# A change to a kernel

A Trainium2 kernel in raw Bass. Each change is traced through the code before it is run; then its result is given, and at the end why.

## The inputs

From the reference program:

~~~python
kernel_name = 'mk_xattn_ffn_d4_seqx_r8_0bc476'
~~~

The reference program's inputs, by name, type and shape:

~~~text
x: float32 [8, 128, 512]
ctx_4096: float32 [8, 128, 512]
mask_BxSxS2_bk0: bool [8, 128, 128]
mask_Bx1x4096_ff1: float32 [8, 1, 512]
mask_1x1xSxS2_ff0: float32 [1, 1, 128, 128]
L0_xattn_position_bias: float32 [32, 128, 128]
L0_xattn_ln_weight: float32 [512]
L0_xattn_w_q: float32 [4096, 512]
L0_xattn_w_k: float32 [4096, 512]
L0_xattn_w_v: float32 [4096, 512]
L0_xattn_w_out: float32 [512, 4096]
L0_ffn_w1: float32 [1376, 512]
L0_ffn_w3: float32 [1376, 512]
L0_ffn_w2: float32 [512, 1376]
L0_ffn_lora_A1: float32 [16, 512]
L0_ffn_lora_B1: float32 [1376, 16]
L0_ffn_lora_A3: float32 [16, 512]
L0_ffn_lora_B3: float32 [1376, 16]
L0_ffn_lora_A2: float32 [16, 1376]
L0_ffn_lora_B2: float32 [512, 16]
L1_xattn_Wq: float32 [64, 128]
L1_xattn_bq: float32 [64]
L1_xattn_Wk: float32 [64, 128]
L1_xattn_bk: float32 [64]
L1_xattn_Wv: float32 [64, 128]
L1_xattn_bv: float32 [64]
L1_xattn_Wo: float32 [128, 64]
L1_xattn_bo: float32 [128]
L1_ffn_c1_w: float32 [16, 512]
L1_ffn_c2_w: float32 [1792, 16]
L1_ffn_w1: float32 [1792, 512]
L1_ffn_w2t: float32 [1792, 512]
L2_xattn_Wq: float32 [4096, 512]
L2_xattn_Wk: float32 [1024, 512]
L2_xattn_Wv: float32 [1024, 512]
L2_xattn_Wo: float32 [512, 4096]
L2_xattn_q_norm_w: float32 [128]
L2_xattn_k_norm_w: float32 [128]
L2_ffn_W_base: float32 [512, 512]
L2_ffn_b_base: float32 [512]
L2_ffn_W_router: float32 [8, 512]
L2_ffn_A: float32 [8, 16, 512]
L2_ffn_B: float32 [8, 512, 16]
L3_xattn_Wq: float32 [512, 4096]
L3_xattn_bq: float32 [4096]
L3_xattn_Wkv: float32 [512, 2048]
L3_xattn_bkv: float32 [2048]
L3_xattn_Wo: float32 [4096, 512]
L3_xattn_bo: float32 [512]
L3_ffn_inter_w: float32 [512, 2048]
L3_ffn_inter_b: float32 [2048]
L3_ffn_output_w: float32 [2048, 512]
L3_ffn_output_b: float32 [512]
~~~

## The kernel

This version passes the check below. Parts that the changes do not touch are left out, as marked.

~~~python
from contextlib import ExitStack
import numpy as np
import concourse.bass as bass
from concourse import mybir
F32 = mybir.dt.float32
F32R = mybir.dt.float32r
I32 = mybir.dt.int32
U8 = mybir.dt.uint8
ALU = mybir.AluOpType
ACT = mybir.ActivationFunctionType
AX = mybir.AxisListType
P = 128
B = 8
S = 128
D = 512
DC = D // P
T = B * S
HALF = T // 2
# ... lines 19 to 31 left out
C_ZERO = 264
# ... lines 33 to 39 left out
def wait(engine, semaphore, value):
    if isinstance(value, int) and value <= 0:
        return
    engine.wait_ge(semaphore, value)
# ... lines 44 to 46 left out
        self.before = before
        self.after = dict(before)
# ... lines 49 to 52 left out
    def wait(self, engine, name, n):
        if isinstance(n, int) and n <= 0:
            return
        engine.wait_ge(self.semaphores[name], n + self.before.get(name, 0))
class Attention:
    def __init__(self, layer, stage, semaphores, before):
# ... lines 59 to 62 left out
        self.normed = layer == 2
        self.first = self.OWN_FIRST if self.own_kv else self.SHARED_FIRST
# ... lines 65 to 74 left out
        totals = dict(split=self.tiles * NG, high_w=self.tiles * NG, sfull=units, rowmax=units if layer == 3 else 0, negmax=units,
                      exps=units, rinv=units, pready=units, tfull=turns, tfree=turns, pv=units, high=units,
# ... lines 77 to 97 left out
    def block(self, n):
        return [t for t in self.order if not (isinstance(n, int) and n == NG - 1 and t[1])]
    def place(self, g, j, what):
# ... lines 101 to 103 left out
        at = self.block(g - ahead if isinstance(g, int) else None).index((what, ahead, j))
        return self.tiles, len(self.first) + at - self.tiles * ahead
    def tile(self, g, j, what):
        per, at = self.place(g, j, what)
        return per * g + at
    def slot(self, g, j, what):
        per, at = self.place(g, j, what)
        return at % self.ring
    def landing(self, g, j, what):
        per, at = self.place(g, j, what)
# ... lines 114 to 127 left out
    def turn(self, g, j, what):
        last = isinstance(g, int) and g == NG - 1
        if self.own_kv:
            order = ["T0", "T1"]
            at = 2 * j
        elif self.normed:
            order = ["T0", "T1"] if j < 2 or last else ["T0", "T1", "B0", "B1"] if j == 2 else ["T0", "T1", "V0", "V1"]
            at = 2 * j if j < 3 or last else 8
        else:
            order = ["T0", "T1", "V0", "V1"]
            at = 2 * j
# ... lines 139 to 141 left out
class FeedForward:
    def __init__(self, name, stage, kind, chunks, semaphores, before, small=(), row=None):
# ... lines 144 to 152 left out
        totals = dict(split=nt, high_w=nt, pre_landed=16 * pre, pre_split=2 * pre, small_landed=16 * len(small),
                      sfull=silu + pick, tfull=pick, made=halves, high=halves, low=halves, outfull=outs, added=outs,
# ... lines 155 to 157 left out
        for i in range(2):
            totals["pfull", i] = n + pre
            totals["pfree", i] = (n + pre) * (kind != "gelu")
# ... lines 161 to 164 left out
    NAMES = ("split high_w pre_landed pre_split small_landed sfull tfull made high low outfull added lowfull low2 "
             "low2_low low_low a_high a_split bmax equal weighed fmax picked").split() + [
# ... lines 167 to 169 left out
    def out_batches(self, g, j):
        if isinstance(g, int) and g == 0 and j < 2:
            return []
        if self.kind == "pick":
            return list(range(BH)) if j % 2 == 0 else list(range(BH, B))
        return list(range(B)) if j % 2 == 0 else []
# ... lines 176 to 183 stand in the diff
            found[n, i] = sem(f"L1_{n}{i}")
    return found
def mixture(sem):
    names = ("a_landed w_landed b_landed a_split w_split a_high w_high full copied route routed expd weighted "
             "turned high outfull added").split()
    return {n: sem(f"M2_{n}") for n in names}
def build(nc, ins, out):
    with ExitStack() as ctx:
        def sb(name, shape, dt=F32):
            return ctx.enter_context(nc.sbuf_tensor(name, shape, dt))
        def bank(name):
            return ctx.enter_context(nc.psum_tensor(name, [P, 512], F32))
        def sem(name):
# ... lines 197 to 203 stand in the diff
            pass
        acts = sb("acts", [P, 4, 2, T], F32R)
        w_in = sb("w_in", [P, 2, 2, D], F32R)
        w_kv = sb("w_kv", [P, 2, 2, D], F32R)
        w_out = sb("w_out", [P, 4, 2, D], F32R)
        sq = sb("sq", [P, T])
        ring = sb("ring", [P, 6, D])
        big = sb("big", [P, 4, T])
# ... lines 212 to 215 left out
        ptbuf = sb("ptbuf", [P, 2, 512])
        mask_bytes = sb("mask_bytes", [P, T // 4], I32)
        maskadd = sb("maskadd", [P, B, S])
        biasbuf = sb("biasbuf", [P, 2, S])
        brow = sb("brow", [P, D])
# ... lines 221 to 236 left out
        rowmax = sb("rowmax", [P, 2, 8])
# ... lines 238 to 242 left out
        with nc.sbuf_tensor("tail1", [P, T], F32) as tail1:
            pass
        low_in = sb("low_in", [P, T], F32R)
        with nc.sbuf_tensor("factors1", [P, 22 * P], F32) as factors1:
            pass
        low_b = sb("low_b", [P, 2, 11 * P], F32R)
        with nc.sbuf_tensor("w_kv2", [P, 2, 2, D], F32R) as w_kv2:
            pass
        with nc.sbuf_tensor("low_a2", [P, 11 * 96], F32R) as low_a2, nc.sbuf_tensor("low_b2", [96, D], F32R) as low_b2:
# ... lines 252 to 260 left out
        turn = bank("turn")
        heado = bank("heado")
        outp = [bank(f"outp{i}") for i in range(2)]
# ... lines 264 to 272 left out
        ln_stats, ln_moments, ln_shifted, ln_newton, ln_rstd, ln_normed, ln_full, ln_high, ln_low, ln_rms, ln_act_normed, ln_kept = (
            sem(f"ln_{n}") for n in "stats moments shifted newton rstd normed full high low rms act_normed kept".split())
# ... lines 275 to 284 left out
        F0 = FeedForward("F0", 1, "silu", 11, ffn_sems, {}, small=[(a2_raw, ins["F0_a2"]), (b2_raw, ins["F0_b2"])])
# ... lines 286 to 290 left out
        F3 = FeedForward("F3", 7, "gelu", 16, ffn_sems, F1.events.after, row=2)
# ... lines 292 to 299 left out
        F0.before, F1.before, LA[2].before, F3.before = (last_uses(A) for A in (LA[0], F0, F1, LA[3]))
# ... lines 301 to 312 left out
        def pe_project_fresh(pe, n, w, slot, half, last=True):
# ... lines 314 to 348 left out
        normed = [tbuf[:, 0, :], tbuf[:, 1, :], pbuf[:, 0, :], pbuf[:, 1, :]]
# ... lines 350 to 362 left out
        def dve_ln_rstd(dve, n, half, arg=None, work=None):
            cols = slice(half * BH, half * BH + BH)
# ... lines 365 to 436 left out
        def take_low_part(dve, A, half):
            A.events.wait(dve, ("pfree", half), 1)
            cols = slice(half * HALF, (half + 1) * HALF)
# ... lines 440 to 448 left out
                F3.events.wait(pe, "split", F3.tile(0, 0, 0) + 1)
# ... lines 450 to 482 left out
        def act_tail(act, n, wait_added, first=0):
# ... lines 484 to 547 left out
                m.wait(sp, "split", A.tile(g, j, what) - (A.ring - 1))
# ... lines 549 to 564 left out
        def attention_pool(pool, A):
            m = A.events
            def split(g, j, what, dst, slot):
                n = A.tile(g, j, what)
                r = A.slot(g, j, what)
                if not (A.own_kv and isinstance(g, int) and g == 0 and (what, 0, j) in A.first[:3]):
                    m.wait(pool, ("landed", r), 16 * A.landing(g, j, what))
                    pool.tensor_tensor(dst[:, slot, 0, :], ring[:, r, :], zeros512, ALU.add).then_inc(m["high_w"], 1)
                m.wait(pool, "high_w", n + 1)
                pool.tensor_tensor(dst[:, slot, 1, :], ring[:, r, :], dst[:, slot, 0, :].bitcast(F32),
                                   ALU.subtract).then_inc(m["split"], 1)
# ... lines 576 to 661 left out
        def pending(A, g, j):
            if isinstance(g, int) and g == 0 and j < 2:
                return g, 0, [[]] * 5
            at = (g, 0) if j >= 2 else (g - 1, 1)
# ... lines 666 to 675 left out
            m.wait(pe, "split", A.tile(g, j + 1, "v") + 1)
# ... lines 677 to 693 left out
            m.wait(pe, "split", A.tile(g, j, what) + 1)
# ... lines 695 to 745 left out
                    m.wait(pe, "split", A.tile(g, 2 * pair + 1, "o") + 1)
# ... lines 747 to 839 left out
                    m.wait(pe, "split", A.tile(NG - 1, 3, "o") + 1)
# ... lines 841 to 883 left out
        def attention_act(act, A):
# ... lines 885 to 895 left out
            def exps(g, j, half):
# ... lines 897 to 982 left out
        def attention_dve(dve, A):
# ... lines 984 to 1011 left out
                dve.tensor_reduce(rowmax[:, half, 0:BH], src, AX.X, ALU.max).then_inc(m["rowmax"], 1)
# ... lines 1013 to 1015 left out
            def normalise(g, j, half):
                u = 2 * (GH * g + j) + half
                m.wait(dve, "exps", u + 1)
                dve.reciprocal(rinv[:, half, 0:BH], rowsum[:, half, 0:BH]).then_inc(m["rinv"], 1)
                m.wait(dve, "rinv", u + 1)
                if A.layer == 0:
                    dve.tensor_tensor(rinv[:, half, 0:BH], rinv[:, half, 0:BH], live[:, half * BH:(half + 1) * BH],
                                      ALU.mult).then_inc(m["rlive"], 1)
                    m.wait(dve, "rlive", u + 1)
                pb = probs[j % 2][:, half, :].rearrange("p (b k) -> p b k", b=BH)
                dve.tensor_tensor(pb, pb, rinv[:, half, 0:BH].unsqueeze(2).broadcast_to([P, BH, S]), ALU.mult)\
                   .then_inc(m["pready"], 1)
# ... lines 1028 to 1037 left out
            def norm_keys(g, j, g2, half):
                cols = slice(half * HALF, (half + 1) * HALF)
# ... lines 1040 to 1051 left out
                dve.tensor_tensor(x[:, b, :], x[:, b, :], outp[b % 2][:, :], ALU.add).then_inc(m["added"], 1)
            def low_part(g, j, half):
                m.wait(dve, "high", 2 * (GH * g + j) + half + 1)
                cols = slice(half * HALF, (half + 1) * HALF)
# ... lines 1056 to 1182 left out
        def ffn_pool_first(pool, A):
# ... lines 1184 to 1192 left out
            if A.kind == "silu":
                m.wait(pool, "small_landed", 32)
                a2 = low_a2[:, :].rearrange("p (c k r) -> p c k r", c=11, k=6)
                for k in range(6):
                    one = pool.tensor_tensor(a2[:, :, k, :], a2_raw.rearrange("p (c r) -> p c r", c=11),
# ... lines 1198 to 1201 left out
                for k in (1, 3, 5):
                    one = pool.tensor_tensor(a2[:, :, k, :], a2_raw.rearrange("p (c r) -> p c r", c=11),
# ... lines 1204 to 1223 left out
        def ffn_pe(pe, A):
# ... lines 1225 to 1242 left out
                        m.wait(pe, "split", A.out_tile(p, slots))
# ... lines 1244 to 1247 left out
                    m.wait(pe, "split", A.out_tile(p, slots))
# ... lines 1249 to 1261 left out
            def chunks(g, js):
                for j in js:
                    c = GH * g + j
                    first = isinstance(c, int) and c == 0
# ... lines 1266 to 1276 left out
                    m.wait(pe, "split", A.tile(g, j, 0) + 1)
# ... lines 1278 to 1295 left out
                        m.wait(pe, "split", A.tile(g, j, 1) + 1)
# ... lines 1297 to 1393 left out
        def ffn_dve(dve, A):
# ... lines 1395 to 1401 left out
                dve.tensor_tensor(x[:, b, :], x[:, b, :], outp[b % 2][:, :], ALU.add).then_inc(m["added"], 1)
            def low_part(c, j, half):
                m.wait(dve, "high", 2 * c + half + 1)
                cols = slice(half * HALF, (half + 1) * HALF)
                dve.tensor_tensor(acts[:, j, 1, cols], pbuf[:, half, :], acts[:, j, 0, cols].bitcast(F32), ALU.subtract)\
                   .then_inc(m["low"], 1)
            def pick(c):
                blocks = lambda ap: ap.rearrange("p (k i) -> p k i", i=32)
                spread = lambda ap: ap.unsqueeze(2).broadcast_to([P, 16, 32])
                for half in range(2):
                    u = 2 * c + half
                    m.wait(dve, "sfull", u + 1)
                    dve.tensor_reduce(blockmax[:, half, :], blocks(score[half][:, :]), AX.X, ALU.max).then_inc(m["bmax"], 1)
                    m.wait(dve, "bmax", u + 1)
                    m.wait(dve, "tfull", u - 1)
                    dve.tensor_tensor(blocks(ptbuf[:, half, :]), blocks(score[half][:, :]), spread(blockmax[:, half, :]),
                                      ALU.is_equal).then_inc(m["equal"], 1)
                for half in range(2):
                    u = 2 * c + half
                    m.wait(dve, "weighed", u + 1)
                    dve.tensor_reduce(firstmax[:, half, :], blocks(ptbuf[:, half, :]), AX.X, ALU.max).then_inc(m["fmax"], 1)
# ... lines 1423 to 1425 left out
            def chunks(g, js):
                for j in js:
                    c = GH * g + j
                    first = isinstance(c, int) and c == 0
                    adds = A.out_batches(g, j)
                    p = 2 * g + (0 if j >= 2 else -1)
                    if A.kind == "silu":
                        for half in range(2):
                            u = 2 * c + half
                            m.wait(dve, "sfull", u + 1)
                            m.wait(dve, ("pfree", half), c + 2)
                            m.wait(dve, "low", u - 1)
                            dve.tensor_tensor(pbuf[:, half, :], score[half][:, :], tbuf[:, half, :], ALU.mult)\
                               .then_inc(m["made"], 1)
                    if A.kind == "pick":
# ... lines 1441 to 1443 left out
                        for half in range(2):
                            u = 2 * c + half
                            m.wait(dve, "tfull", u + 1)
                            m.wait(dve, ("pfree", half), c + 2)
                            m.wait(dve, "low", u - 1)
                            dve.tensor_tensor(pbuf[:, half, :], ln_banks[half][:, :], tbuf[:, half, :], ALU.mult)\
                               .then_inc(m["made"], 1)
# ... lines 1451 to 1464 left out
            for half in range(2 if A.kind == "silu" else 0):
                m.wait(dve, "low2", half + 1)
                cols = slice(half * HALF, (half + 1) * HALF)
# ... lines 1468 to 1470 left out
            def last_add(b):
                add(p, b, summed=A is not F3)
                m.wait(dve, "added", B * p + b + 1)
            if A.kind == "silu":
                dve.wait_ge(L1["all_landed"], 16)
                dve.tensor_scalar(dead1, mask1, 0.0, None, ALU.is_le).then_inc(L1["dead_made"], 1)
# ... lines 1477 to 1480 left out
        def row_sp(sp, n, name):
            wait(sp, row_added, B * n)
            if n == 0:
                sp.wait_ge(L1["v_made"], B)
                sp.wait_ge(L1["out_full"], B)
            sp.dma_start(brow[:, :], ins[name].partition_broadcast(P)).then_inc(row_landed, 16)
# ... lines 1487 to 1491 left out
        PATCH = D // P
        H1, DH1 = 8, 8
        E1 = H1 * DH1
        UNITS = 2 * PATCH
        STACK, ROWS = 96, 98
        xn1 = [sq[:, i * D:(i + 1) * D] for i in range(2)]
        l1w = biasbuf[:, :, :].rearrange("p a n -> p (a n)")
        wv1, wo1 = l1w[:, 0:E1], l1w[0:E1 + 1, E1:E1 + P]
        wq3 = mask_bytes[:, 0:2 * STACK].bitcast(F32)
        bq3, bk3 = l1w[:, E1 + P:E1 + P + 2], vecs[:, V_BK1:V_BK1 + 2]
        v1 = spread1[:, :].rearrange("p (k n e) -> p k n e", k=2, n=PATCH)
        kstk = spare[:, :].bitcast(F32R).rearrange("p (k s n) -> p k s n", k=2, s=2)
        qstk = stacks1[:, 0:4 * D].rearrange("p (k s n) -> p k s n", k=2, s=2)
        kbd = stacks1[:, 4 * D:12 * D].rearrange("p (u n) -> p u n", u=UNITS)
        kraw1 = maskadd[:, :, :].rearrange("p b n -> p (b n)").rearrange("p (s n) -> p s n", s=2)
        live1 = brow[0:STACK, :]
# ... lines 1508 to 1525 stand in the diff
            sp.dma_start(brow[:, 0:2 * E1], ins["L1_w"][:, 0:2 * E1]).then_inc(m["w_landed"], 16)
            sp.dma_start(l1w[:, 0:E1 + P], ins["L1_w"][:, 2 * E1:3 * E1 + P]).then_inc(m["w_landed"], 16)
            F0.events.wait(sp, "split", 3 * F0.chunks)
            sp.dma_start(mask1, ins["mask1"]).then_inc(m["all_landed"], 16)
            def mask_row(b, rows):
                return ins["mask1"][b:b + 1].rearrange("a n -> (a n)").partition_broadcast(rows)
            def tail(b):
                sp.dma_start(tail_mask[b], mask_row(b, E1)).then_inc(m["tail_landed", b // 6], 16)
            def rows(b):
                sp.wait_ge(m["dead_made"], 1)
                if b == 0:
                    F0.events.wait(sp, "outfull", B * ((F0.chunks + 1) // 2))
                wait(sp, m["blocked"], UNITS * (b - 1))
                for s in range(2):
                    for r in range(2):
                        sp.dma_start(krows[r:r + 1, b % 2, s, :], dead1[b:b + 1, :]).then_inc(m["rows_landed", b % 2], 16)
            for b in range(B):
                wait(sp, m["v_full"], b - 1)
                sp.dma_start(ring[:, b % 2, :], ins["ctx_tok"][b:b + 1].rearrange("a p n -> (a p) n"))\
                  .then_inc(m["ctx_landed", b % 2], 16)
                wait(sp, m["live_made"], b - 1)
# ... lines 1547 to 1552 stand in the diff
                    for c in range(B):
                        tail(c)
                    for dst, src in F1.small:
                        sp.dma_start(dst, src).then_inc(F1.events["small_landed"], 16)
                if b > 1:
                    rows(b - 1)
            sp.wait_ge(m["v_full"], B)
            rows(B - 1)
            sp.wait_ge(m["live_made"], B)
        def l1_pool(pool):
            m = L1
# ... lines 1564 to 1575 stand in the diff
                pool.tensor_scalar(live1, ring[0:STACK, 2 + b % 2, :], 0.0, None, ALU.is_gt).then_inc(m["live_made"], 1)
                pool.wait_ge(m["live_made"], b + 1)
            def low_of_factors(n):
                F1.events.wait(pool, "a_high", n + 1)
                cols = slice(7 * P * n, 7 * P * (n + 1))
                pool.tensor_tensor(low_c2[32:64, cols], c2_raw[32:64, cols],
# ... lines 1582 to 1584 left out
            pool.wait_ge(m["w_made"], 3)
            mask_keys(0)
            F0.events.wait(pool, "outfull", B * ((F0.chunks + 1) // 2))
            for b in range(B):
                wait(pool, m["blocked"], UNITS * b)
                for s in range(2):
                    pool.wait_ge(m["k_high"], 2 * b + s + 1)
                    pool.tensor_tensor(kstk[32:64, b % 2, s, :], kraw1[32:64, s, :], kstk[32:64, b % 2, s, :].bitcast(F32),
                                       ALU.subtract).then_inc(m["k_low"], 1)
                pool.wait_ge(m["k_low"], 2 * b + 2)
# ... lines 1595 to 1599 left out
                for u in range(UNITS):
# ... lines 1601 to 1603 left out
                    wait(pool, m["sfull"], UNITS * (b - 1) + u + 1)
                    pool.tensor_tensor(kbd[0:ROWS, u, :].rearrange("p (h j) -> p h j", h=4),
                                       kstk[0:ROWS, b % 2, s, n * P:(n + 1) * P].bitcast(F32).unsqueeze(1)
                                       .broadcast_to([ROWS, 4, P]), heads, ALU.mult).then_inc(m["blocked"], 1)
        def l1_pool_tail(pool):
            m = L1
            pool.wait_ge(m["mask_row_landed"], 16)
            pool.wait_ge(m["tail_landed", 0], 96)
            pool.wait_ge(m["tail_landed", 1], 32)
            for b in range(B):
                pool.wait_ge(m["gelu"], b + 1)
                pool.tensor_tensor(o1[b], o1[b], tail_mask[b], ALU.mult).then_inc(m["weighed"], 1)
        def l1_pe(pe):
            m = L1
            pe.wait_ge(m["w_landed"], 32)
            pe.wait_ge(m["w_made"], 3)
            def project_k(b, s):
                pe.wait_ge(m["normed"], b + 1)
                if s == 0:
                    wait(pe, m["v_made"], b)
                else:
                    wait(pe, m["q_low"], 2 * b)
                pe.matmul(proj[s][0:STACK, :], wk3[:, s * STACK:(s + 1) * STACK], xn1[b % 2], start=True, stop=True)\
                  .then_inc(m["k_full"], 1)
            def project_q(b, s):
                pe.wait_ge(m["k_masked"], 2 * b + s + 1)
                pe.matmul(proj[s][0:STACK, :], wq3[:, s * STACK:(s + 1) * STACK], xn1[b % 2], start=True, stop=True)\
                  .then_inc(m["q_full"], 1)
            def project_v(b):
                pe.wait_ge(m["ctx_landed", b % 2], 16 * (b // 2 + 1))
                pe.wait_ge(m["q_low"], 2 * b + 1)
                for n in range(PATCH):
                    mm = pe.matmul(proj[0][:, n * E1:(n + 1) * E1], ring[:, b % 2, n * P:(n + 1) * P], wv1, start=True, stop=True)
                mm.then_inc(m["v_full"], 1)
            def scores(u):
                b, n, s = u // UNITS, u % UNITS // 2, u % 2
                pe.wait_ge(m["blocked"], u + 1)
                pe.wait_ge(m["q_low"], 2 * b + s + 1)
                wait(pe, m["exps"], u - 1)
                pe.matmul(score[s][:, :], qstk[0:ROWS, b % 2, s, n * P:(n + 1) * P], kbd[0:ROWS, u % UNITS, :],
                          start=True, stop=True).then_inc(m["sfull"], 1)
            def turn_probabilities(u):
                s = u % 2
                pe.wait_ge(m["exps"], u + 1)
                wait(pe, m["tfree", s], u // 2)
                for h in range(4):
                    mm = pe.transpose(turn1[s][:, h * P:(h + 1) * P], pbuf[:, s, h * P:(h + 1) * P], ident)
# ... lines 1651 to 1669 stand in the diff
                if i < 2:
                    project_k(b + 1, i)
                elif i < 4:
                    project_q(b + 1, i - 2)
                elif i == 5:
                    project_v(b + 1)
            for s in range(2):
                project_k(0, s)
# ... lines 1678 to 1685 stand in the diff
                if u >= 2:
# ... lines 1687 to 1700 stand in the diff
                  .then_inc(m["out_full"], 1)
            pe_tail(pe, 3, out_product)
        def l1_act(act):
            m = L1
            act.wait_ge(m["w_landed"], 32)
            act.activation(bq3[0:STACK, :], vecs[0:STACK, V_BQ1:V_BQ1 + 2], ACT.Copy, scale=float(DH1) ** -0.5)\
               .then_inc(m["w_made"], 1)
            for dst, at, scale in ((wq3, 0, float(DH1) ** -0.5), (wk3[:, :], E1, 1.0)):
                act.activation(dst.rearrange("p (s r e) -> p s r e", s=2, r=3),
                               brow[:, at:at + E1].rearrange("p (s e) -> p s e", s=2).unsqueeze(2).broadcast_to([P, 2, 3, 32]),
                               ACT.Copy, scale=scale).then_inc(m["w_made"], 1)
            act.wait_ge(m["w_made"], 3)
            def deviations(b):
                F0.events.wait(act, "added", B * ((F0.chunks - 1) // 2) + b + 1)
                act_ln_deviations(act, 2, b)
            def high_of_keys(b, s):
                act.wait_ge(m["k_masked"], 2 * b + s + 1)
                wait(act, m["blocked"], UNITS * (b - 1))
                act.activation(kstk[0:STACK, b % 2, s, :], kraw1[0:STACK, s, :], ACT.Copy).then_inc(m["k_high"], 1)
            def high_of_queries(b, s):
                act.wait_ge(m["q_full"], 2 * b + s + 1)
                wait(act, m["sfull"], UNITS * (b - 1))
                act.activation(qstk[0:STACK, b % 2, s, :], proj[s][0:STACK, :], ACT.Identity, bias=bq3[0:STACK, s:s + 1])\
                   .then_inc(m["q_high"], 1)
            def exps(u):
                s = u % 2
                act.wait_ge(m["rowmax"], u + 1)
                wait(act, m["tfull"], u - 1)
# ... lines 1729 to 1731 left out
                a.then_inc(m["exps"], 1)
            def take_turned(u):
                act.wait_ge(m["tfull"], u + 1)
                wait(act, m["av"], u - 1)
                act.activation(ptbuf[:, 0, :], turn1[0][:, :], ACT.Copy).then_inc(m["tfree", 0], 1)
            def round_factors(n):
                F1.events.wait(act, "small_landed", 16)
                if n < 2:
                    cols = slice(7 * P * n, 7 * P * (n + 1))
                    act.activation(c2_rounded if n == 0 else c2_second, c2_raw[32:64, cols], ACT.Copy)\
                       .then_inc(F1.events["a_high"], 1)
# ... lines 1743 to 1748 stand in the diff
                    round_factors(i - 5)
                if i in (1, 2):
# ... lines 1751 to 1762 stand in the diff
                high_of_queries(0, s)
            for b in range(BH + 2, B):
                deviations(b)
            act.wait_ge(ln_moments, 8 * 2 + B)
            for u in range(UNITS * B):
                exps(u)
                if u >= 2 and u % 2 == 0:
# ... lines 1770 to 1777 stand in the diff
            act_tail(act, 3, lambda b: act.wait_ge(m["added"], b + 1))
        def l1_dve(dve, add_of):
            m = L1
            def norm(b):
                wait(dve, m["q_full"], 2 * b - 2)
                dve.wait_ge(ln_rms, centred(2, b // BH))
                dve.tensor_scalar(xn1[b % 2], x[:, b, :], rstd[:, b:b + 1], recentre[:, b:b + 1], ALU.mult, ALU.add)\
                   .then_inc(m["normed"], 1)
            def take_keys(b, s):
                dve.wait_ge(m["k_full"], 2 * b + s + 1)
                dve.wait_ge(m["live_made"], b + 1)
                wait(dve, m["k_low"], 2 * (b - 1) + s + 1)
                dve.scalar_tensor_tensor(kraw1[0:STACK, s, :], proj[s][0:STACK, :], bk3[0:STACK, s:s + 1], live1, ALU.add,
                                         ALU.mult).then_inc(m["k_masked"], 1)
            def low_of_queries(b, s):
                dve.wait_ge(m["q_high"], 2 * b + s + 1)
                dve.scalar_tensor_tensor(qstk[64:STACK, b % 2, s, :], proj[s][64:STACK, :], bq3[64:STACK, s:s + 1],
# ... lines 1795 to 1801 stand in the diff
                dve.tensor_copy(most, made[:, :, 0:H1 // 2 - 1, :])
                dve.tensor_copy(rest, made[:, :, H1 // 2 - 1, :]).then_inc(m["v_made"], 1)
            def maxima(u):
                s = u % 2
                dve.wait_ge(m["sfull"], u + 1)
                wait(dve, m["exps"], u - 1)
                dve.tensor_reduce(negmax[:, s, 0:4], score[s][:, :].rearrange("p (h j) -> p h j", h=4), AX.X, ALU.max,
                                  negate=True).then_inc(m["rowmax"], 1)
            def take_turned(u):
# ... lines 1811 to 1828 stand in the diff
                        take_keys(b + 1, i)
                    elif i in (4, 5):
                        low_of_queries(b + 1, i - 4)
                    elif i == 6:
# ... lines 1833 to 1849 stand in the diff
            norm(0)
            norm(1)
            for s in range(2):
                take_keys(0, s)
            add_of(BH + 2)
# ... lines 1855 to 1858 left out
            for u in range(UNITS * B):
                maxima(u)
                if u >= 2 and u % 2:
                    take_turned(u - 2)
                extras(u // UNITS, u % UNITS)
# ... lines 1864 to 1874 stand in the diff
                dve.wait_ge(m["added"], b + 1)
            dve_tail(dve, 3, add)
        EXPERTS, RANK = 8, 16
        ER = EXPERTS * RANK
        HL = ER + EXPERTS
# ... lines 1880 to 1883 left out
        def m2_sp(sp):
            m = M2
            LA[2].events.wait(sp, "split", LA[2].tiles * NG)
            sp.dma_start(ring[:, 0:4, 0:HL], ins["M2_a"]).then_inc(m["a_landed"], 16)
            sp.dma_start(ring[:, 5, :], ins["M2_b"]).then_inc(m["b_landed"], 16)
            row_sp(sp, 0, "M2_bias")
            sp.wait_ge(m["a_split"], 1)
            sp.dma_start(ring[:, 0:4, :], ins["M2_w"]).then_inc(m["w_landed"], 16)
        def m2_pool(pool):
# ... lines 1893 to 1896 left out
            zeros = consts[:, C_ZERO:C_ZERO + 1].unsqueeze(2)
            pool.tensor_tensor(w_low[:, :, 0, :], raw, zeros.broadcast_to([P, 4, HL]), ALU.add).then_inc(m["a_high"], 1)
# ... lines 1899 to 1902 left out
            pool.wait_ge(m["w_landed"], 16)
# ... lines 1904 to 1908 left out
        def m2_pe(pe):
# ... lines 1910 to 1918 left out
            def base(b):
                wait(pe, m["added"], b - 1)
# ... lines 1921 to 1939 left out
        def m2_act(act):
# ... lines 1941 to 1943 left out
            for b in range(B):
                act.wait_ge(m["turned"], b + 1)
                wait(act, m["outfull"], b - 1)
                act.activation(ptbuf[:, b % 2, 0:P], proj[b % 2][:, 0:P], ACT.Copy).then_inc(m["high"], 1)
                if 2 <= b < BH + 3:
                    act.wait_ge(m["added"], b - 1)
                    act_ln_deviations(act, 6, b - 2)
            act_tail(act, 6, lambda b: act.wait_ge(m["added"], b + 1), first=BH + 1)
        def m2_dve(dve):
# ... lines 1953 to 1958 left out
            wide = [t.rearrange("p (b e f) -> p b e f", b=B, e=EXPERTS) for t in (tbuf[:, 0, :], tbuf[:, 1, :])]
            mine = logits.unsqueeze(3).broadcast_to([P, B, EXPERTS, EXPERTS])
            other = logits.unsqueeze(2).broadcast_to([P, B, EXPERTS, EXPERTS])
            dve.tensor_tensor(wide[0], other, mine, ALU.is_gt).then_inc(m["route"], 1)
            dve.tensor_tensor(wide[1], other, mine, ALU.is_equal).then_inc(m["route"], 1)
            dve.wait_ge(m["route"], 2)
            less = consts[:, C_LESS:C_LESS + 64].unsqueeze(1).broadcast_to([P, B, 64])
            dve.tensor_tensor(tbuf[:, 1, :].rearrange("p (b n) -> p b n", b=B), tbuf[:, 1, :].rearrange("p (b n) -> p b n", b=B),
                              less, ALU.mult).then_inc(m["route"], 1)
            dve.wait_ge(m["route"], 3)
            dve.tensor_tensor(tbuf[:, 0, :], tbuf[:, 0, :], tbuf[:, 1, :], ALU.add).then_inc(m["route"], 1)
            dve.tensor_reduce(rowmax[:, 0, :], logits, AX.X, ALU.max).then_inc(m["route"], 1)
# ... lines 1971 to 1973 left out
            dve.tensor_reduce(rt[0], wide[0], AX.X, ALU.add).then_inc(m["route"], 1)
# ... lines 1975 to 2135 left out
        block = ctx.enter_context(nc.Block())
# ... lines 2137 to 2141 left out
            LA[0].events.wait(sp, "split", LA[0].tiles * NG)
# ... lines 2143 to 2154 left out
            LA[3].events.wait(sp, "split", LA[3].tiles * NG)
# ... lines 2156 to 2226 left out
def layout(inputs):
# ... lines 2228 to 2239 left out
    for at, name in ((V_BQ1, "bq"), (V_BK1, "bk")):
        for s in range(2):
            vecs[:96, at + s] = np.tile(i[f"L1_xattn_{name}"][32 * s:32 * s + 32], 3)
# ... lines 2243 to 2247 left out
    a["L0_wv"] = i["L0_xattn_w_v"].reshape(NH // 2, 2 * P, 2, 2, P).transpose(0, 2, 4, 3, 1).reshape(NH, P, D)
    a["L0_wo"] = i["L0_xattn_w_out"].T.reshape(NH, P, D)
    a["L2_wq"], a["L2_wk"], a["L2_wv"] = (tiles(i[f"L2_xattn_W{n}"]) for n in "qkv")
    a["L2_wo"] = i["L2_xattn_Wo"].T.reshape(NH, P, D)
    a["L3_wq"] = tiles(i["L3_xattn_Wq"].T)
    a["L3_wk"] = tiles(i["L3_xattn_Wkv"][:, :1024].T)
    a["L3_wv"] = tiles(i["L3_xattn_Wkv"][:, 1024:].T)
    a["L3_wo"] = i["L3_xattn_Wo"].reshape(NH, P, D)
# ... lines 2256 to 2258 left out
    a["F0_out"] = pad_rows(i["L0_ffn_w2"].T, hid0).reshape(11, P, D)
    pre = np.zeros((P, D), np.float32)
    for k in range(3):
        pre[16 * k:16 * k + 16], pre[64 + 16 * k:80 + 16 * k] = i["L0_ffn_lora_A1"], i["L0_ffn_lora_A3"]
    a["F0_pre"] = tiles(pre)[0]
    none = np.zeros((16, hid0), np.float32)
    a["F0_b"] = np.concatenate([b1.T, b1.T, b1.T, none, b3.T, b3.T, b3.T, none])
    a["F0_b2"] = np.concatenate([i["L0_ffn_lora_B2"].T] * 6)
# ... lines 2267 to 2272 stand in the diff
    a["F1_c2"] = np.concatenate([i["L1_ffn_c2_w"].T] * 4)
    a["F1_in"] = tiles(i["L1_ffn_w1"])
    a["F1_out"] = i["L1_ffn_w2t"].reshape(14, P, D)
    a["mask2"] = i["mask_1x1xSxS2_ff0"].reshape(S, S)
    experts = np.concatenate([i["L2_ffn_A"].reshape(P, D), i["L2_ffn_W_router"]])
    a["M2_a"] = experts.T.reshape(DC, P, -1).transpose(1, 0, 2)
    a["M2_w"] = i["L2_ffn_W_base"].T.reshape(DC, P, D).transpose(1, 0, 2)
    a["M2_b"] = i["L2_ffn_B"].transpose(0, 2, 1).reshape(P, D)
    a["M2_bias"], a["L3_bo"], a["F3_bias"] = i["L2_ffn_b_base"], i["L3_xattn_bo"], i["L3_ffn_output_b"]
    a["F3_in"] = tiles(i["L3_ffn_inter_w"].T)
    a["F3_out"] = i["L3_ffn_output_w"].reshape(16, P, D)
    return {k: np.ascontiguousarray(n) for k, n in a.items()}
def kernel(**inputs):
# ... lines 2286 to 2289 left out
    ins = {k: nc.dram_tensor(f"in_{k}", a.shape, mybir.dt.from_np(a.dtype), kind="ExternalInput").ap()
# ... lines 2291 to 2295 left out
~~~

## The check

Each version is built for the chip and then run in the instruction-level simulator with its race detector on. The run must end, and the outputs must be finite and agree with the reference within bounds. A version can fail by a data race, a semaphore race, a deadlock, NaN or inf, wrong values, a read of memory that it has not written, or a refusal by the build. The simulator fills memory that was never written with NaN and refuses most reads of bytes that still belong to an earlier tile.

## Change 1, to the kernel above

~~~diff
--- before.py
+++ after.py
@@ -176,8 +176,8 @@
     def out_tile(self, pair, slots):
         return len(self.what) * (2 * pair + len(slots))
 def small_attention(sem):
-    names = ("w_landed w_made mask_row_landed all_landed padded q_rows normed live_made dead_made k_full k_masked k_high k_low blocked q_full "
-             "q_high q_low v_full v_made sfull rowmax exps tfull av inverted onorm gelu weighed out_full added").split()
+    names = ("w_landed w_made mask_row_landed all_landed padded taken normed live_made dead_made k_full k_masked k_high k_low blocked q_full "
+             "q_high q_low v_full v_made sfull rowmax exps tfull av inverted inverse_spread onorm gelu weighed out_full added").split()
     found = {n: sem(f"L1_{n}") for n in names}
     for n in ("ctx_landed", "mask_landed", "tail_landed", "rows_landed", "tfree"):
         for i in range(2):
@@ -197,7 +197,8 @@
             return ctx.enter_context(nc.semaphore(name))
         x = sb("x", [P, B, D])
         ctxT = sb("ctxT", [P, 2, DC, T], F32R)
-        with nc.sbuf_tensor("spread1", [P, 4 * T], F32) as spread1, nc.sbuf_tensor("inverse1", [P, D], F32) as inv1:
+        with nc.sbuf_tensor("spread1", [P, 2 * T], F32) as spread1, nc.sbuf_tensor("pattern1", [P, 64 + 4 * 64], F32) as pattern1, \
+             nc.sbuf_tensor("inverse1", [P, S], F32) as inverse1:
             pass
         xnT = sb("xnT", [P, 2, DC, T], F32R)
         with nc.sbuf_tensor("stacks1", [P, 6 * T], F32R) as stacks1:
@@ -1508,18 +1509,20 @@
         mask1, dead1 = ring[E1:E1 + B, 4, :], ring[E1:E1 + B, 5, :]
         krows = spare[STACK:ROWS, :].rearrange("p (k s n) -> p k s n", k=2, s=2)
         o1 = [flat[0:E1, b * D:(b + 1) * D] for b in range(B)]
-        turn1, sum1 = [turn, outp[0]], [heado, outp[1]]
+        turn1, made1 = [turn, outp[0]], [heado, outp[1]]
         tail_mask = [tbuf[0:E1, b, :] for b in range(2)] + [ring[0:E1, 4 + b, :] for b in range(2)] + \
                     [tail1[0:E1, b * D:(b + 1) * D] for b in range(2)] + \
                     [factors1[0:E1, 14 * P + b * D:14 * P + (b + 1) * D] for b in range(2)]
-        def diagonal_blocks(k, first):
-            wide = spread1[:, k * 4 * H1 * E1:(k + 1) * 4 * H1 * E1].rearrange("p (m e) -> p m e", m=2 * PATCH)
-            return [wide[:, :, h * (E1 + DH1) + first:h * (E1 + DH1) + first + DH1] for h in range(H1 // 2)]
         def all_blocks(k):
-            wide = spread1[:, k * 4 * H1 * E1:(k + 1) * 4 * H1 * E1].rearrange("p (m e) -> p m e", m=2 * PATCH)
-            every, most = E1 + DH1, H1 // 2 - 1
+            wide = spread1[:, k * T:(k + 1) * T].rearrange("p (m e) -> p m e", m=2 * PATCH)
+            every, most = 32 + DH1, H1 // 2 - 1
             padded = wide[:, :, 0:most * every].rearrange("p m (h e) -> p m h e", h=most)
             return padded[:, :, :, 0:DH1], wide[:, :, most * every:most * every + DH1]
+        def ones_at(n, h):
+            at = 30 - (8 * n + 2 * h)
+            return pattern1[:, at:at + 32]
+        def chosen(n):
+            return pattern1[E1:P, 64 + n * E1:64 + (n + 1) * E1]
         def l1_sp(sp):
             m = L1
             F0.events.wait(sp, "pre_split", 2)
@@ -1547,6 +1550,8 @@
                 sp.dma_start(ring[:, 2 + b % 2, :], mask_row(b, P)).then_inc(m["mask_landed", b % 2], 16)
                 if b == 1:
                     F0.events.wait(sp, "outfull", B * ((F0.chunks + 1) // 2))
+                    sp.wait_ge(m["w_landed"], 32)
+                    sp.dma_start(pattern1[:, :], ins["L1_pattern"]).then_inc(m["w_landed"], 16)
                     rows(0)
                     sp.dma_start(flat[E1:E1 + 1, :], ins["mask1"].rearrange("b n -> (b n)").partition_broadcast(1))\
                       .then_inc(m["mask_row_landed"], 16)
@@ -1564,12 +1569,8 @@
             F0.events.wait(pool, "sfull", 2 * F0.chunks)
             for k in range(2):
                 pool.memset(v1[:, k, :, :], 0.0).then_inc(m["padded"], 1)
-                pool.wait_ge(m["padded"], 2 * k + 1)
-                for block in diagonal_blocks(k, E1 // 2):
-                    one = pool.memset(block, 1.0)
-                one.then_inc(m["padded"], 1)
             heads = consts[0:ROWS, C_HEADS:C_HEADS + 4].unsqueeze(2).broadcast_to([ROWS, 4, P])
-            pool.wait_ge(m["padded"], 4)
+            pool.wait_ge(m["padded"], 2)
             def mask_keys(b):
                 pool.wait_ge(m["mask_landed", b % 2], 16 * (b // 2 + 1))
                 wait(pool, m["k_masked"], 2 * b)
@@ -1651,19 +1652,30 @@
                 mm.then_inc(m["tfull"], 1)
             def values(u):
                 b, n = u // UNITS, u % UNITS // 2
+                made = made1[b % 2]
                 if n == 0:
                     pe.wait_ge(m["v_made"], b + 1)
-                if n % 2 == 0:
-                    wait(pe, m["onorm"], 4 * b - 2 + n)
+                    wait(pe, m["onorm"], b - 1)
+                    wait(pe, m["taken"], b - 1)
+                if u == 0:
+                    pe.wait_ge(m["w_landed"], 48)
                 for s in range(2):
                     pe.wait_ge(m["tfree", s], u // 2 + 1)
                 for h in range(4):
                     for s in range(2):
-                        e = (4 * s + h) * E1
-                        mm = pe.matmul(sum1[n // 2][s * E1:(s + 1) * E1, n % 2 * P:(n % 2 + 1) * P], v1[:, b % 2, n, e:e + E1],
-                                       ptbuf[:, s, h * P:(h + 1) * P], start=h == 0, stop=h == 3)
+                        e = (4 * s + h) * 32
+                        pe.matmul(made[32 * s:32 * s + 32, n * P:(n + 1) * P], v1[:, b % 2, n, e:e + 32],
+                                  ptbuf[:, s, h * P:(h + 1) * P], start=h == 0, stop=h == 3)
+                    for s in range(2):
+                        mm = pe.matmul(made[E1 + 32 * s:E1 + 32 * s + 32, 0:P], ones_at(n, h), ptbuf[:, s, h * P:(h + 1) * P],
+                                       start=n == 0 and h == 0, stop=n == PATCH - 1 and h == 3)
                         if h == 3:
                             mm.then_inc(m["av"], 1)
+            def spread_inverse(b):
+                pe.wait_ge(m["inverted"], b + 1)
+                for n in range(PATCH):
+                    mm = pe.matmul(made1[b % 2][E1:P, n * P:(n + 1) * P], chosen(n), inverse1[E1:P, :], start=True, stop=True)
+                mm.then_inc(m["inverse_spread"], 1)
             def extras(b, i):
                 if b + 1 >= B:
                     return
@@ -1678,8 +1690,8 @@
             for s in range(2):
                 project_q(0, s)
             project_v(0)
-            pe.wait_ge(m["q_rows"], 1)
-            pe.wait_ge(m["padded"], 4)
+            pe.wait_ge(m["w_made"], 4)
+            pe.wait_ge(m["padded"], 2)
             for u in range(UNITS * B):
                 scores(u)
                 extras(u // UNITS, u % UNITS)
@@ -1687,14 +1699,17 @@
                     turn_probabilities(u - 2)
                 if u >= 4 and u % 2 == 0:
                     values(u - 4)
+                if u >= UNITS and u % UNITS == 6:
+                    spread_inverse(u // UNITS - 1)
             u = UNITS * B
             turn_probabilities(u - 2)
             values(u - 4)
             turn_probabilities(u - 1)
             values(u - 2)
+            spread_inverse(B - 1)
             def out_product(b):
                 if b == 1:
-                    pe.wait_ge(m["onorm"], 4 * B)
+                    pe.wait_ge(m["onorm"], B)
                 pe.wait_ge(m["weighed"], b + 1)
                 wait(pe, m["added"], b - 1)
                 pe.matmul(outp[b % 2][:, :], wo1, flat[0:E1 + 1, b * D:(b + 1) * D], start=True, stop=True)\
@@ -1743,6 +1758,8 @@
                     return
                 act.activation(low_c2[0:32, :], c2_raw[0:32, :], ACT.Copy).then_inc(F1.events["a_high"], 1)
             def extras(b, i):
+                if b and i == 5:
+                    take_outputs(b - 1)
                 if b + 1 >= B:
                     return
                 if b == 3 and i > 4:
@@ -1751,12 +1768,15 @@
                     high_of_keys(b + 1, i - 1)
                 elif i in (3, 4):
                     high_of_queries(b + 1, i - 3)
+            def take_outputs(b):
+                act.wait_ge(m["av"], UNITS * (b + 1))
+                act.activation(o1[b], made1[b % 2][0:E1, :], ACT.Copy).then_inc(m["taken"], 1)
             for b in range(BH + 2):
                 deviations(b)
             F0.events.wait(act, "outfull", B * ((F0.chunks + 1) // 2))
             act.activation(qstk[STACK:ROWS, :, :, :], consts[STACK:ROWS, C_ZERO:C_ZERO + 1].unsqueeze(2).unsqueeze(3)
                            .broadcast_to([2, 2, 2, D]), ACT.Identity, bias=consts[STACK:ROWS, C_HEADS + 4:C_HEADS + 5])\
-               .then_inc(m["q_rows"], 1)
+               .then_inc(m["w_made"], 1)
             for s in range(2):
                 high_of_keys(0, s)
             for s in range(2):
@@ -1770,8 +1790,9 @@
                     take_turned(u - 2)
                 extras(u // UNITS, u % UNITS)
             take_turned(UNITS * B - 2)
+            take_outputs(B - 1)
             for b in range(B):
-                act.wait_ge(m["onorm"], 4 * b + 4)
+                act.wait_ge(m["onorm"], b + 1)
                 act.activation(o1[b], o1[b], ACT.Gelu, bias=vecs[0:E1, V_BV1:V_BV1 + 1]).then_inc(m["gelu"], 1)
             ffn_act_first(act, F1)
             ffn_act_high(act, F1, 0, 0, "out")
@@ -1795,7 +1816,7 @@
                                          qstk[64:STACK, b % 2, s, :].bitcast(F32), ALU.add, ALU.subtract).then_inc(m["q_low"], 1)
             def take_values(b):
                 dve.wait_ge(m["v_full"], b + 1)
-                dve.wait_ge(m["padded"], 2 * min(b + 1, 2))
+                dve.wait_ge(m["padded"], min(b + 1, 2))
                 wait(dve, m["av"], UNITS * (b - 1))
                 made = proj[0][:, 0:PATCH * E1].rearrange("p (m h d) -> p m h d", m=2 * PATCH, h=H1 // 2)
                 most, rest = all_blocks(b % 2)
@@ -1811,18 +1832,13 @@
                 dve.wait_ge(m["tfull"], u + 1)
                 wait(dve, m["av"], u - 1)
                 dve.tensor_copy(ptbuf[:, 1, :], turn1[1][:, :]).then_inc(m["tfree", 1], 1)
-            def invert(b, n):
-                dve.wait_ge(m["av"], UNITS * b + 4 * (n // 2 + 1))
-                wait(dve, m["onorm"], 4 * b - 2 + n // 2 * 2)
-                dve.reciprocal(inv1[:, n * P:(n + 1) * P], sum1[n // 2][:, n % 2 * P:(n % 2 + 1) * P])\
-                   .then_inc(m["inverted"], 1)
-            def normalise(b, half):
-                dve.wait_ge(m["inverted"], PATCH * b + 2 * half + 2)
-                cols = slice(2 * half * P, 2 * (half + 1) * P)
-                for s in range(2):
-                    sums, values = slice(s * E1 + 32, (s + 1) * E1), slice(s * E1, s * E1 + 32)
-                    dve.tensor_tensor(o1[b][32 * s:32 * s + 32, cols], sum1[half][values, 0:2 * P], inv1[sums, cols], ALU.mult)\
-                       .then_inc(m["onorm"], 1)
+            def invert(b):
+                dve.wait_ge(m["av"], UNITS * (b + 1))
+                dve.reciprocal(inverse1[E1:P, :], made1[b % 2][E1:P, 0:P]).then_inc(m["inverted"], 1)
+            def normalise(b):
+                dve.wait_ge(m["inverse_spread"], b + 1)
+                dve.wait_ge(m["taken"], b + 1)
+                dve.tensor_tensor(o1[b], o1[b], made1[b % 2][E1:P, :], ALU.mult).then_inc(m["onorm"], 1)
             def extras(b, i):
                 if b + 1 < B:
                     if i < 2:
@@ -1833,17 +1849,10 @@
                         take_values(b + 1)
                 if b + 2 < B and i == 6:
                     norm(b + 2)
-                if i == 7:
-                    invert(b, 0)
-                if b:
-                    if i == 0:
-                        invert(b - 1, 1)
-                    elif i == 2:
-                        normalise(b - 1, 0)
-                    elif i in (3, 4):
-                        invert(b - 1, i - 1)
-                    elif i == 6:
-                        normalise(b - 1, 1)
+                if b and i == 3:
+                    invert(b - 1)
+                if b and i == 7:
+                    normalise(b - 1)
             for b in range(BH + 2):
                 add_of(b)
             dve_ln_rstd(dve, 2, 0)
@@ -1864,11 +1873,8 @@
                 if u == 3:
                     dve_ln_rstd(dve, 2, 1, outp[1][:, 0:BH], outp[1][:, BH:B])
             take_turned(UNITS * B - 1)
-            invert(B - 1, 1)
-            normalise(B - 1, 0)
-            for n in range(2, PATCH):
-                invert(B - 1, n)
-            normalise(B - 1, 1)
+            invert(B - 1)
+            normalise(B - 1)
             def add(b):
                 dve.wait_ge(m["out_full"], b + 1)
                 dve_add_sum(dve, b, outp[b % 2][:, :]).then_inc(m["added"], 1)
@@ -2267,6 +2273,13 @@
     a["F0_a2"] = pad_rows(i["L0_ffn_lora_A2"].T, hid0).reshape(11, P, 16).transpose(1, 0, 2).reshape(P, -1)
     a["L1_w"] = np.concatenate([i["L1_xattn_Wq"].T, i["L1_xattn_Wk"].T, i["L1_xattn_Wv"].T,
                                 pad_rows(np.concatenate([i["L1_xattn_Wo"].T, i["L1_xattn_bo"][None]]), P)], axis=1)
+    pattern = np.zeros((P, 64 + 256), np.float32)
+    pattern[:, 30:32] = 1
+    for n in range(4):
+        for h in range(8):
+            at = 64 + 64 * n + 8 * h
+            pattern[64 + h // 4 * 32 + 8 * n + 2 * (h % 4), at:at + 8] = 1
+    a["L1_pattern"] = pattern
     a["ctx_tok"] = i["ctx_4096"]
     a["mask1"] = i["mask_Bx1x4096_ff1"].reshape(B, D)
     a["F1_pre"] = tiles(pad_rows(np.concatenate([i["L1_ffn_c1_w"]] * 4), P))[0]
~~~

### Trace

1. Hunks in order.
   - Semaphores: `q_rows` goes; `taken` and `inverse_spread` come (net one more).
   - `spread1` shrinks to 2T and `inverse1` to [128,128]; `pattern1` [128,320] is added inside the area `xnT` later takes.
   - `sum1` becomes `made1`, the banks `[heado, outp[1]]`, now picked by b%2. `all_blocks` gets 32-wide heads; `ones_at` and `chosen` are new.
   - SP: a third `w_landed` DMA.
   - Pool: ones memsets removed, `padded` ends at 2.
   - PE: `values` rewritten, `spread_inverse` added, waits `w_made` 4 and `onorm` B.
   - ACT: `take_outputs`; the row write increments `w_made`.
   - DVE: `invert` and `normalise` once per batch.
   - Host: `L1_pattern`.

2. Value layout. `v1` splits 2048 columns as k=2, n=4, e=256. `all_blocks(k)` takes 1024 columns as m=8 groups of 128. With `every`=40, heads 0..2 land at 0, 40, 80 and head 3 at 120..127, so head h of group m=2n+s sits at 32h+8h. PE reads `e = (4 * s + h) * 32`, 32 wide: group 2n+s, head h, values in local columns 8h..8h+7, zeros elsewhere. Output row 32s+8h+d equals 8(4s+h)+d, the natural order. The zeros come from the whole-slot memset, and `padded` >= min(b+1,2) covers slot b%2. Layout agrees.

3. Sums. `ones_at` starts at 30-(8n+2h): 30 for n=h=0, 0 for n=h=3, never negative. Ones at columns 30:32 appear at local 8n+2h and +1. Over 4 patches and 4 heads all 32 rows of each upper quadrant receive a positive sum, so could the reciprocal meet zero? No row is missed. `chosen(n)` has ones at row 64+32(h//4)+8n+2(h%4), columns 8h..8h+7 of its 64; the last slice ends at 320. Product row 64+8h+d is then the inverse for head h, patch n, matching `o1` row 8h+d.

4. Accumulation bits. The Trainium skill's PSUM page says a starting matmul clears the whole bank over the quadrants it writes. Value groups start at h==0 for each n in quadrants 0 and 1; each quadrant finishes one n before the next start. Could those starts break the sums held open over n? The sums live in quadrants 2 and 3, started only at n==0,h==0. `spread_inverse(b-1)` uses the other bank. The sums survive.

5. Operands. M=32 outputs begin at 0, 32, 64 and 96. `spread_inverse` has K=64 at partitions 64..127 and output at 64..127, cols 128: legal. All are F32. `normalise` has one PSUM input and one SBUF input, so the two-SBUF-input quadrant hazard does not arise. `reciprocal` works on 64x128 on both sides.

6. `av` counting. Per pair, the s=0 sum matmul at h==3 increments, then s=1: two per n, eight per batch. ACT `take_turned(u)` waits `av` u-1; at u=2 that is 1, the s=0 sum, which is the last reader of `ptbuf[:,0]`. DVE at u=3 waits 2, after the last reader of `ptbuf[:,1]`. PE matmuls complete in program order, so both overwrites are guarded.

7. Pattern load. SP waits F0 `outfull` 48, all F0 output products, before writing into the `xnT` area; F0 input projections precede them on PE. SP waits `w_landed` 32 before issuing the third DMA, so can a wait for 32 be met by the new increment? No: it is issued only after 32 stands. PE waits 48 at u==0 before the first `ones_at`. The DMA is [128,320] to [128,320].

8. `w_made`. ACT gives 1+2=3, waits 3, then the fourth write later. Waits for 3 are met by the first three alone; PE waits 4 before `scores`, replacing `q_rows`. No other `w_made` producer is printed. Pool loses `padded` 4 for 2, with exactly two memsets.

9. Bank reuse. `values` at n==0 waits `onorm` b-1 and `taken` b-1. For b=2: normalise(0) and take_outputs(0) done, the last users of `heado`. For b=1 both are 0 and skipped; `outp[1]` was last the `dve_ln_rstd` scratch at u==3. PE reaches values(8) at u=12, after scores(12), which waited for exps dependent on later `rowmax` increments by DVE. Ordered.

10. Progress in batch b=1. PE u=10: scores(10), turn(8), values(6), which needs ACT `take_turned(6)` at u=8 and DVE `take_turned(7)` at u=9; `av` reaches 8. DVE u=11: needs sfull 12 and then invert(0) with `av` 8. ACT u=13: take_outputs(0). PE u=14: spread_inverse(0) needs `inverted` 1, from DVE u=11. DVE u=15: normalise(0) needs `inverse_spread` 1 from PE u=14 and `taken` 1 from ACT u=13. scores(15) follows the spread, which does not need DVE u=15. No cycle. At b=2, values(16) at PE u=20 needs `onorm` 1, set at DVE u=15.

11. The end. values(60), turn(63), values(62), then spread_inverse(7). DVE: take_turned(63), invert(7), normalise(7). ACT: take_turned(62), take_outputs(7), then gelu waits `onorm` b+1. None needs a later item of PE. `out_product(0)` writes `outp[0]`, whose last reader take_turned(63) was awaited through `tfree` in values(62). `out_product(1)` waits `onorm` 8 before `outp[1]`.

12. `inverse1` reuse: invert(1) at u=19 follows normalise(0) at u=15, which waited `inverse_spread` 1, so PE has finished reading. The in-place `o1` update waits `taken`, and gelu waits `onorm`.

13. Concurrent access in one bank. ACT take_outputs reads quadrants 0,1 while DVE invert reads, or PE spread_inverse writes, quadrants 2,3. Nothing orders `take_outputs` against `spread_inverse`, or against `invert` in the last batch. The skill's PSUM page measures different quadrants of one bank as clean, and the partition ranges are disjoint. Against PE's other writes, its K=64 row tile could only collide with another row tile's write of the same tiling mode in its quadrants; here the earlier writes there finished before `inverted`, the later ones wait on `onorm`.

14. Removed waits. The old `invert` waited on `onorm` for `inv1`; step 12 replaces it. The half-bank `onorm` waits are replaced by step 9. The semaphore total rises by one; other allocations are left out, so no total can be formed. Space in the `xnT` area falls from 18432 to 8192+1280+512=9984 bytes.

15. Weighing: layout, counts, order and progress all close. The riskiest new access is the simultaneous use of one `made1` bank by ACT on 0:64 and PE or DVE on 64:128, closed by the quadrant split `[0:E1, :]` against `[E1:P, ...]`. A lesser doubt is the semaphore budget. A pass is expected.

Verdict before the run: it passes the check (chance of passing: 80 in 100).

### Result

The version passed the check. It also gave the right result on a Trainium2 chip.

## Why change 1 passed

A near version was refused by the build:

~~~text
AssertionError: tensor_tensor: in0 and in1 cannot both be in PSUM; an instruction reads at most one non-scalar input from PSUM (copy one to SBUF first)
  line 1479, in ffn_dve: l1_dve(dve, last_add)
  line 1864, in l1_dve: extras(u // UNITS, u % UNITS)
  line 1847, in extras: normalise(b - 1)
  line 1833, in normalise: dve.tensor_tensor(o1[b], made1[b % 2][0:E1, :], made1[b % 2][E1:P, :], ALU.mult).then_inc(m["onorm"], 1)
~~~

From that version to this one (the hunks that bear on the fault; 2 others are left out):

~~~diff
--- before.py
+++ after.py
@@ -177,5 +177,5 @@
         return len(self.what) * (2 * pair + len(slots))
 def small_attention(sem):
-    names = ("w_landed w_made mask_row_landed all_landed padded q_rows normed live_made dead_made k_full k_masked k_high k_low blocked q_full "
+    names = ("w_landed w_made mask_row_landed all_landed padded taken normed live_made dead_made k_full k_masked k_high k_low blocked q_full "
              "q_high q_low v_full v_made sfull rowmax exps tfull av inverted inverse_spread onorm gelu weighed out_full added").split()
     found = {n: sem(f"L1_{n}") for n in names}
@@ -1657,4 +1657,5 @@
                     pe.wait_ge(m["v_made"], b + 1)
                     wait(pe, m["onorm"], b - 1)
+                    wait(pe, m["taken"], b - 1)
                 if u == 0:
                     pe.wait_ge(m["w_landed"], 48)
@@ -1758,4 +1759,6 @@
                 act.activation(low_c2[0:32, :], c2_raw[0:32, :], ACT.Copy).then_inc(F1.events["a_high"], 1)
             def extras(b, i):
+                if b and i == 5:
+                    take_outputs(b - 1)
                 if b + 1 >= B:
                     return
@@ -1766,4 +1769,7 @@
                 elif i in (3, 4):
                     high_of_queries(b + 1, i - 3)
+            def take_outputs(b):
+                act.wait_ge(m["av"], UNITS * (b + 1))
+                act.activation(o1[b], made1[b % 2][0:E1, :], ACT.Copy).then_inc(m["taken"], 1)
             for b in range(BH + 2):
                 deviations(b)
@@ -1785,4 +1791,5 @@
                 extras(u // UNITS, u % UNITS)
             take_turned(UNITS * B - 2)
+            take_outputs(B - 1)
             for b in range(B):
                 act.wait_ge(m["onorm"], b + 1)
@@ -1831,5 +1838,6 @@
             def normalise(b):
                 dve.wait_ge(m["inverse_spread"], b + 1)
-                dve.tensor_tensor(o1[b], made1[b % 2][0:E1, :], made1[b % 2][E1:P, :], ALU.mult).then_inc(m["onorm"], 1)
+                dve.wait_ge(m["taken"], b + 1)
+                dve.tensor_tensor(o1[b], o1[b], made1[b % 2][E1:P, :], ALU.mult).then_inc(m["onorm"], 1)
             def extras(b, i):
                 if b + 1 < B:
~~~

The easiest place to break was the product in `normalise`. The values of a batch are in `made1[b % 2][0:E1, :]` and the spread inverses in `made1[b % 2][E1:P, :]`, so both factors start out in PSUM.

The near version multiplied them directly. The build refused it: "in0 and in1 cannot both be in PSUM". The message states the rule. The Trainium skill's PSUM page agrees: a VectorE instruction takes at most one tensor input from PSUM, and trn2 reads a second one as zeros without an error. That outcome was not run for the near version.

Here ScalarE first copies the values to SBUF with `act.activation(o1[b], made1[b % 2][0:E1, :], ACT.Copy)`, after `av` reaches `UNITS * (b + 1)`. `normalise` then waits for `taken` at b+1 and reads `o1[b]` from SBUF and only the inverses from PSUM.

The extra reader of the bank is covered before reuse. `values` waits for `onorm` and `taken` at b-1, and `onorm` already implies `taken`. The ScalarE copy may run beside `invert` or `spread_inverse`, but it uses partitions 0 to 63 and they use 64 to 127. The PSUM page measures accesses in different quadrants of one bank as clean.

The trace in hindsight. The forecast was right. Step 5 decided it: "`normalise` has one PSUM input and one SBUF input" is exactly what separates this version from the refused one. Steps 9, 10 and 12 carry the new copy's ordering: bank reuse through `onorm` and `taken`, progress through batch 1, and the in-place `o1` update behind `taken`.

Recounted: eight `av` increments per batch, `w_made` 4, `w_landed` 48, `outfull` 48, 9984 bytes against 18432.

Step 7's order of the F0 projections and step 14's semaphore budget rested partly on left-out lines. The result settles the budget doubt of step 15. For the shared bank of step 13, the quadrant rule is the ground, and the correct chip result agrees with it.

To carry over. When a VectorE two-tensor operation is rewritten to take matmul results, check the memory of both tensor inputs, since only one may be in PSUM. If one is copied to SBUF first, check the wait before its use and the wait before the bank is written again.
